# Macaron transformer block: routed expert FFNs around causal grouped-query attention

A Trainium2 kernel in raw Bass, and a series of changes to it. Each change is traced through the code, then its result is given.

The kernel runs a mixture-of-experts FFN over four blocks of 512 tokens, then attention over 16 steps (four key/value groups times four batches, four heads per step), then a second FFN. Each engine has its own queue: PE does matmuls and transposes into PSUM, ACT does the activations and the leading halves of hi/lo operand splits, DVE does products, remainders and norm statistics, Pool does powers, sums and rotary steps, and SP is a further queue. The FFN streams 16 expert chunks per block through the ring `ex_ps`, the four-slot rings `s_ring` and `u_ring`, and the pair `w_ps`; `z`, `zh`, `zl` and `x` are shared by the phases. Order between the queues comes from hand-placed semaphores whose awaited values are computed from block, chunk, step and row numbers, some with a head start such as `SILU0` or `MULT0`.

## The inputs

The reference program's inputs, by name, type and shape:

~~~text
L0_attn_x: float32 [4, 512, 256]
L0_attn_wq: float32 [2048, 256]
L0_attn_wk: float32 [512, 256]
L0_attn_wv: float32 [512, 256]
L0_attn_wo: float32 [256, 2048]
L0_attn_key_weights: float32 [16]
L0_ffn_router_w: float32 [256, 8]
L0_ffn_router_b: float32 [8]
L0_ffn_expert_w: float32 [8, 256, 256]
L0_ffn_expert_b: float32 [8, 256]
L0_ffn_proj_w: float32 [256, 256]
L0_ffn_proj_b: float32 [256]
L0_ffn_norm_w: float32 [256]
~~~

## The kernel

This version passes the check below. Parts that the changes do not touch are left out, as marked.

~~~python
from contextlib import ExitStack
import numpy as np
import concourse.bass as bass
from concourse import mybir
F32 = mybir.dt.float32
F32R = mybir.dt.float32r
U32 = mybir.dt.uint32
ALU = mybir.AluOpType
ACT = mybir.ActivationFunctionType
P = 128
D = 256
C = D // P
BATCH, SEQ = 4, 512
TOKENS = BATCH * SEQ
TILES = TOKENS // P
BT = SEQ // P
HEADS, KV, HD = 16, 4, 128
G = HEADS // KV
NR = G + 1
E = 8
LN_EPS = 1e-5
RMS_EPS = 1e-6
QKV = (G + 2) * HD
GW = C * QKV + G * D
COLS = C * E + C * D + E * C
ROWS = 2 * D + 2 * E + HEADS
BIG = 1e30
ROPE_BASE = 10000.0
# ... lines 29 to 34 left out
def ffn_phase(nc, tag, d, shared, step_sems, passed, first, split, out):
    x, ident, z, zh, zl, e_raw, wa_hi, wa_lo, cosT, sinT, ga, gb, gc, vT = shared
    raw_done, vt_done, wb_in, swap_in = step_sems
    with ExitStack() as ctx:
        def sb(name, shape, dt=F32):
            return ctx.enter_context(nc.sbuf_tensor(f"{tag}_{name}", shape, dt))
        def ps(name, shape):
            return ctx.enter_context(nc.psum_tensor(f"{tag}_{name}", shape, F32))
        def sem(name):
            return ctx.enter_context(nc.semaphore(f"{tag}_{name}"))
# ... lines 45 to 100 left out
        RING = len(ex_ps)
# ... lines 102 to 104 left out
        SUMS = (1, 2, 3, 5, 7)
        ACC = C * len(SUMS)
        PAIRS = C * 2
        GATE = 20
        LAST = BATCH - 1
# ... lines 110 to 170 left out
        def _(pool):
# ... lines 172 to 175 left out
            pool.tensor_tensor(warm[:, 1], warm[:, 0], mhalf[:], ALU.pow).then_inc(half_set, 1)
            def rstd(j):
                pool.wait_ge(ln_var, j - J0 + 1)
                pool.tensor_tensor(rs[:], ve[:], mhalf[:], ALU.pow).then_inc(rstd_done, 1)
# ... lines 180 to 194 left out
            def add_rows(i):
                pool.wait_ge(xn_done, BT * i + BT)
                xb = x[:, bass.ds(i * BT, BT), :]
                pool.tensor_tensor(xb, xb, y[:], ALU.add).then_inc(x_done, 1)
            def body(i, prev, more):
                if more or first:
                    rstd(i + 1)
                if prev:
                    inverse_rms(i - 1)
                if first and not more:
                    scale_queries(i)
                for j, e in enumerate(SUMS if more else SUMS[:-1]):
                    for f in range(C):
                        n = C * e + f
                        if e < 4:
                            pool.wait_ge(mult_done, MULT0 + C * E * i + n + 1)
                        else:
                            pool.wait_ge(pair_done, PAIRS * i + C * (e // 2 - 2) + f + 1)
                        if j > 0:
                            pool.wait_ge(acc_done, ACC * i + C * (j - 1) + f + 1)
                        pool.tensor_tensor(acc[:, f, :], acc[:, f, :], u_ring[n % 4][:], ALU.add).then_inc(acc_done, 1)
                    if e == 3:
                        if first and more:
                            scale_queries(i)
                        if more:
                            residual(i + 1)
                        if prev:
                            add_rows(i - 1)
# ... lines 223 to 236 left out
        def _(dve):
            dve.sem_inc(mult_done, MULT0)
            def norm_stats(j):
                b, k = block_of(j), (j - J0) * BT
                if isinstance(j, int) and j >= BATCH:
                    dve.wait_ge(x_done, X0 + b + 1)
                for t in range(BT):
                    dve.bn_stats(st[:, t, :], x[:, bass.ds(b * BT + t, 1), :]).then_inc(ln_stats, 1)
                dve.wait_ge(ln_stats, k + BT).then_inc(passed, 1)
                for t in range(BT):
                    dve.bn_aggr(mv[:, t, :], st[:, t, :]).then_inc(ln_aggr, 1)
                dve.wait_ge(ln_aggr, k + BT)
                dve.tensor_scalar(ve[:], mv[:, :, 1], LN_EPS, None, ALU.add).then_inc(ln_var, 1)
            def norm_rows(j):
                b = block_of(j)
                dve.wait_ge(rstd_done, j - J0 + 1)
                if isinstance(j, int) and j > BATCH:
                    dve.wait_ge(tz_done, C * j)
                elif not isinstance(j, int) or j > 0:
                    dve.wait_ge(zres_done, j)
                for t in range(BT):
                    dve.tensor_scalar(z[:, t, :], x[:, bass.ds(b * BT + t, 1), :], mv[:, t, 0:1], rs[:, t:t + 1],
                                      ALU.subtract, ALU.mult).then_inc(z_done, 1)
            def z_rest(j):
                for c in range(C):
                    dve.wait_ge(zhi_done, C * (j - J0) + c + 1)
                    to = bass.ds(block_of(j) * SEQ, SEQ)
                    dve.tensor_tensor(zl[:, c, to], t_ps[c][:], zh[:, c, to].bitcast(F32), ALU.subtract).then_inc(zlo_done, 1)
            def gating(j):
                g = GATE * j
# ... lines 267 to 275 left out
                dve.wait_ge(gate, g + 6)
                dve.tensor_tensor(gap[:].unsqueeze(2), top[:, :, 0:1], top[:, :, 1:2], ALU.subtract).then_inc(gap_done, 1)
                for t in range(BT):
                    dve.max_index(topi[:, t, :], top[:, t, :], lg[:, t, :]).then_inc(gate, 1)
# ... lines 280 to 296 left out
                dve.tensor_copy(fw[:, :, 0:E], full_hi[:].bitcast(F32)).then_inc(gate, 1)
                dve.tensor_tensor(fw[:, :, E:2 * E], full[:], full_hi[:].bitcast(F32), ALU.subtract).then_inc(fw_done, 1)
            def expert_rest(e):
                dve.wait_ge(e_hi_done, e + 1)
                dve.tensor_tensor(e_lo[:, e, :], e_raw[:, e, :], e_hi[:, e, :].bitcast(F32), ALU.subtract).then_inc(e_lo_done, 1)
            def sum_rest(i):
                for f in range(C):
                    dve.wait_ge(chi_done, C * i + f + 1)
                    dve.tensor_tensor(cl[:, f, :], acc[:, f, :], ch[:, f, :].bitcast(F32), ALU.subtract).then_inc(clo_done, 1)
            def add_residual(i, u):
                if u == 0:
                    dve.wait_ge(x_done, X0 + i)
                    dve.wait_ge(zres_done, i + 1)
                dve.wait_ge(y_done, 2 * i + u + 1)
                dve.tensor_tensor(y[:, 2 * u:2 * u + 2, :], w_ps[u][:].rearrange("p (t d) -> p t d", t=2),
                                  zres[:, bass.ds((i % 2) * BT + 2 * u, 2), :], ALU.add).then_inc(yadd_done, 1)
            def mean_square(i):
                dve.wait_ge(sq_done, BT * i + BT)
                dve.tensor_scalar(ms[:], ss[:], 1.0 / D, RMS_EPS, ALU.mult, ALU.add).then_inc(rms, 1)
            def scale_rows(i):
                dve.wait_ge(rr_done, i + 1)
                for t in range(BT):
                    dve.scalar_tensor_tensor(out=y[:, t, :], in0=y[:, t, :], scalar=rr[:, t:t + 1], in1=n_w,
                                             op0=ALU.mult, op1=ALU.mult).then_inc(xn_done, 1)
            def group_rest(i, half):
                part = slice(half * GW // 2, (half + 1) * GW // 2)
                dve.wait_ge(a_hi_done, 2 * i + half + 1)
                dve.tensor_tensor(a_lo[:, part], a_raw[:, part], a_hi[:, part].bitcast(F32), ALU.subtract).then_inc(a_lo_done, 1)
            def body(i, prev, more):
                gating(i)
                if prev:
                    sum_rest(i - 1)
                else:
                    for e in range(E // 2, E):
                        expert_rest(e)
                    dve.wait_ge(e_hi_done, E + 1)
                    dve.tensor_tensor(p_lo[:], p_raw, p_hi[:].bitcast(F32), ALU.subtract).then_inc(p_split, 1)
                if more or first:
                    norm_stats(i + 1)
                if prev:
                    add_residual(i - 1, 0)
                    add_residual(i - 1, 1)
                group_at = (E - 2, E - 1) if more else (2, 3)
                for e in range(E):
                    for f in range(C):
                        n = C * e + f
                        dve.wait_ge(silu_done, SILU0 + C * E * i + n + 1)
                        if f == 0:
                            dve.wait_ge(sel_done, E * i + e + 1)
                        if e in (3, 4, 5, 7):
                            dve.wait_ge(acc_done, ACC * i + C * (3 if e == 7 else e - 3) + f + 1)
                        if e == 6:
                            dve.wait_ge(pair_done, PAIRS * i + f + 1)
                        to = acc[:, f, :] if e == 0 else u_ring[n % 4][:]
                        dve.tensor_tensor(to, s_ring[n % 4][:], w_ps[e % 2][:], ALU.mult).then_inc(mult_done, 1)
                    if e == 0 and prev:
                        mean_square(i - 1)
                    if e == 0 and (more or first):
                        norm_rows(i + 1)
                    if e == 2 and prev:
                        scale_rows(i - 1)
                    if e == 4 and (more or first):
                        z_rest(i + 1)
                    if e in (5, 7):
                        dve.wait_ge(mult_done, MULT0 + C * E * i + C * e + C)
                        for f in range(C):
                            even, odd = u_ring[(C * (e - 1) + f) % 4], u_ring[(C * e + f) % 4]
                            dve.tensor_tensor(odd[:], odd[:], even[:], ALU.add).then_inc(pair_done, 1)
                    if first and e in group_at:
                        group_rest(i, group_at.index(e))
                if not more:
                    dve.wait_ge(pair_done, PAIRS * i + PAIRS)
                    dve.wait_ge(acc_done, ACC * i + ACC - C)
                    for f in range(C):
                        dve.tensor_tensor(acc[:, f, :], acc[:, f, :], u_ring[(C * (E - 1) + f) % 4][:], ALU.add).then_inc(acc_done, 1)
            if not first:
                expert_rest(0)
            dve.memset(fw[:], 0.0).then_inc(setup, 1)
            dve.memset(r_hl[:].bitcast(F32), 0.0).then_inc(setup, 1)
            dve.memset(r_h0[:].bitcast(F32), 0.0).then_inc(setup, 1)
            if first:
                dve.wait_ge(x_in[0], 16)
                norm_stats(0)
            dve.wait_ge(cols_in, 16)
            dve.wait_ge(setup, 3)
            dve.tensor_copy(r_hl[:, :, 0:E], r_raw).then_inc(r_split, 1)
            dve.tensor_copy(r_h0[:, :, 0:E], r_raw).then_inc(r_split, 1)
            dve.wait_ge(r_split, 2)
            dve.tensor_tensor(r_hl[:, :, E:2 * E], r_raw, r_hl[:, :, 0:E].bitcast(F32), ALU.subtract).then_inc(r_split, 1)
            if first:
                norm_rows(0)
                z_rest(0)
            for e in range(0 if first else 1, E // 2):
                expert_rest(e)
            dve.wait_ge(pick_in, 16)
            dve.tensor_copy(pick[:], pick_raw).then_inc(pick_done, 1)
# ... lines 393 to 405 left out
            if first:
                norm_stats(BATCH + 1)
            add_residual(LAST, 0)
            if first:
                norm_rows(BATCH + 1)
            add_residual(LAST, 1)
            for u in range(2):
# ... lines 413 to 426 left out
        def _(act):
            act.sem_inc(silu_done, SILU0)
            def z_lead(j):
                for c in range(C):
                    act.wait_ge(tz_done, C * (j - J0) + c + 1)
                    act.activation(zh[:, c, bass.ds(block_of(j) * SEQ, SEQ)], t_ps[c][:], ACT.Copy).then_inc(zhi_done, 1)
            def logits_out(j):
                act.wait_ge(rout_done, j + 1)
                act.activation(rT[:], t_ps[0][0:2 * E, :], ACT.Copy).then_inc(rT_done, 1)
            def half_tanh(j):
                act.wait_ge(gap_done, j + 1)
                act.activation(th[:], gap[:], ACT.Tanh, scale=0.5).then_inc(tanh_done, 1)
            def weights_out(j):
                act.wait_ge(tw_done, j + 1)
                act.activation(wT[:], t_ps[0][0:2 * E, :], ACT.Copy).then_inc(wT_done, 1)
            def expert_lead(e):
                if first:
                    act.wait_ge(e_in[e], 16)
                act.activation(e_hi[:, e, :], e_raw[:, e, :], ACT.Copy).then_inc(e_hi_done, 1)
            def silu(i, e):
                for f in range(C):
                    n = C * e + f
                    act.wait_ge(ex_done, C * E * i + n + 1)
                    act.wait_ge(mult_done, C * E * i + n + 1)
                    act.activation(s_ring[n % 4][:], ex_ps[n % RING][:], ACT.Silu,
                                   bias=e_bias[:, n:n + 1]).then_inc(silu_done, 1)
            def sum_lead(i):
                for f in range(C):
                    act.wait_ge(acc_done, ACC * i + ACC - C + f + 1)
                    act.activation(ch[:, f, :], acc[:, f, :], ACT.Copy).then_inc(chi_done, 1)
            def squares(i):
                for t in range(BT):
                    act.wait_ge(yadd_done, 2 * i + t // 2 + 1)
                    act.activation(sq[:, t, :], y[:, t, :], ACT.Square, accum_out=ss[:, t:t + 1]).then_inc(sq_done, 1)
# ... lines 461 to 467 left out
            def step_out(k):
                act.wait_ge(ex_done, C * E * BATCH + k + 1)
                if k < NR:
                    if k == 0:
                        act.wait_ge(a_lo_done, C * KV)
                    act.activation(raw[k], ex_ps[k % RING][:], ACT.Copy).then_inc(raw_done, 1)
                else:
                    act.activation(vT[:], ex_ps[k % RING][:], ACT.Copy).then_inc(vt_done, 1)
            def body(i, prev, more):
                if first or prev:
                    logits_out(i)
                silu(i, 0)
                if not (first or prev):
                    logits_out(i)
                silu(i, 1)
                half_tanh(i)
                if prev:
                    sum_lead(i - 1)
                else:
                    for e in range(E // 2, E):
                        expert_lead(e)
                    act.activation(p_hi[:], p_raw, ACT.Copy).then_inc(e_hi_done, 1)
                weights_out(i)
                if prev:
                    squares(i - 1)
                group_at = (E - 3, E - 2) if more else (2, 3)
                for e in range(2, E):
                    silu(i, e)
                    if e == 4 and (more or first):
                        z_lead(i + 1)
                    if first and e in group_at:
                        group_lead(i, group_at.index(e))
            if not first:
                expert_lead(0)
            act.wait_ge(half_set, 2)
            act.activation(warm[:, 2], warm[:, 0], ACT.Silu).then_inc(half_set, 1)
            if first:
                z_lead(0)
            for e in range(0 if first else 1, E // 2):
                expert_lead(e)
            act.wait_ge(cols_in, 16)
            body(0, False, True)
# ... lines 510 to 515 left out
            sum_lead(LAST)
            squares(LAST)
            if first:
                z_lead(BATCH + 1)
# ... lines 520 to 522 left out
        def _(pe):
# ... lines 524 to 531 left out
            def router(j):
                if first or not (isinstance(j, int) and j == 0):
                    pe.wait_ge(zlo_done, C * (j - J0) + C)
                b = bass.ds(j * SEQ, SEQ)
                for c in range(C):
                    pe.matmul(t_ps[0][:], r_hl[:, c, :], zh[:, c, b], start=(c == 0), stop=False)
                    r = pe.matmul(t_ps[0][:], r_h0[:, c, :], zl[:, c, b], start=False, stop=(c == C - 1))
                r.then_inc(rout_done, 1)
            def logits_back(j):
                pe.wait_ge(rT_done, j + 1).then_inc(passed, 1)
                for t in range(BT):
                    r = pe.transpose(t_ps[1][:, t * 2 * E:(t + 1) * 2 * E], rT[:, t * P:(t + 1) * P], ident[0:2 * E, 0:2 * E])
                r.then_inc(tb_done, 1)
            def weights_T(j):
                pe.wait_ge(fw_done, j + 1)
                for t in range(BT):
                    r = pe.transpose(t_ps[0][:, t * P:(t + 1) * P], fw[:, t, :], ident[:])
                r.then_inc(tw_done, 1)
            def expert(i, e):
                if isinstance(i, int) and i == 0:
                    pe.wait_ge(e_lo_done, e + 1)
                for f in range(C):
                    n = C * e + f
                    pe.wait_ge(silu_done, C * E * i + n + 1)
                    bank = ex_ps[n % RING][:]
                    b = bass.ds(i * SEQ, SEQ)
                    for c in range(C):
                        w = slice(c * D + f * P, c * D + (f + 1) * P)
                        pe.matmul(bank, e_hi[:, e, w], zh[:, c, b], start=(c == 0), stop=False)
                        pe.matmul(bank, e_hi[:, e, w], zl[:, c, b], start=False, stop=False)
                        r = pe.matmul(bank, e_lo[:, e, w], zh[:, c, b], start=False, stop=(c == C - 1))
                    r.then_inc(ex_done, 1)
            def select(i, e, prev):
                if e == 0:
                    pe.wait_ge(wT_done, i + 1)
                if e < 2 and prev:
                    pe.wait_ge(yadd_done, 2 * (i - 1) + e + 1)
                if e >= 2:
                    pe.wait_ge(mult_done, MULT0 + C * E * i + C * (e - 1))
                pe.matmul(w_ps[e % 2][:], pick[:, e, :], wT[:], start=True, stop=True).then_inc(sel_done, 1)
            def project(i):
                if isinstance(i, int) and i == LAST:
                    pe.wait_ge(mult_done, MULT0 + C * E * BATCH)
                pe.wait_ge(clo_done, C * i + C)
                for u in range(2):
                    for t in range(2):
                        tok = slice((2 * u + t) * P, (2 * u + t + 1) * P)
                        o = w_ps[u][:, t * D:(t + 1) * D]
                        for f in range(C):
                            pe.matmul(o, ch[:, f, tok], p_hi[:, f, :], start=(f == 0), stop=False)
                            pe.matmul(o, ch[:, f, tok], p_lo[:, f, :], start=False, stop=False)
                            r = pe.matmul(o, cl[:, f, tok], p_hi[:, f, :], start=False, stop=(f == C - 1))
                    r.then_inc(y_done, 1)
            def step_project(k):
                if k < RING:
                    pe.wait_ge(silu_done, C * E * BATCH + k + 1)
                else:
                    pe.wait_ge(raw_done, k - RING + 1)
                (hi, lo), w = ((wa_hi, wa_lo), k) if k < 2 else (wb, k - 2)
                w = slice(w * HD, (w + 1) * HD)
                for c in range(C):
# ... lines 593 to 596 left out
            def body(i, prev, more):
                if first or prev:
                    router(i)
                    expert(i, 0)
                    logits_back(i)
                    expert(i, 1)
                else:
                    expert(i, 0)
                    pe.wait_ge(r_split, 3)
                    router(i)
                    expert(i, 1)
                    logits_back(i)
                if prev:
                    expert(i, 2)
                weights_T(i)
                if prev:
                    project(i - 1)
                else:
                    pe.wait_ge(pick_done, 1)
                select(i, 0, prev)
                if not prev:
                    expert(i, 2)
                expert(i, 3)
                select(i, 1, prev)
                if more or first:
                    transpose_z(i + 1)
                select(i, 2, prev)
                expert(i, 4)
                select(i, 3, prev)
                expert(i, 5)
                select(i, 4, prev)
                expert(i, 6)
                select(i, 5, prev)
                select(i, 6, prev)
                expert(i, 7)
                select(i, 7, prev)
            if first:
                pe.wait_ge(ident_in, 16)
                transpose_z(0)
                pe.wait_ge(r_split, 3)
            body(0, False, True)
            pe.wait_ge(p_split, 1)
            with pe.Fori(1, LAST) as i:
                body(i, True, True)
# ... lines 641 to 652 left out
def attention_phase(nc, d, shared, step_sems, passed, split):
# ... lines 654 to 656 left out
    with ExitStack() as ctx:
        def sb(name, shape, dt=F32):
            return ctx.enter_context(nc.sbuf_tensor(f"at_{name}", shape, dt))
        def ps(name, shape):
            return ctx.enter_context(nc.psum_tensor(f"at_{name}", shape, F32))
        def sem(name):
            return ctx.enter_context(nc.semaphore(f"at_{name}"))
        STEPS = KV * BATCH
        OFF = [P * (i * (i + 1) // 2) for i in range(BT)]
        TRI = OFF[-1] + BT * P
        QT = (3, 2, 0, 1)
        FILL = (((0, 0, 4 * P),), ((1, 0, 3 * P), (3, 3 * P, P)), ((2, 0, 2 * P),))
        NF = len(FILL)
        FCOL, FLEN = (0, SEQ, 2 * SEQ), (SEQ, SEQ, 2 * P)
# ... lines 671 to 689 left out
        PLACE = {3: (0, 0), 2: (1, 0), 0: (1, 3 * P), 1: (2, 0)}
# ... lines 691 to 699 left out
        NORMS = ((0, BATCH - 2, pj), (1, BATCH - 1, pj), (2, 0, sc[:2]))
        EARLY = 3
# ... lines 702 to 705 left out
        BANK = {K: 0, Q0: 1, V: 0, Q1: 1, VT: 0, Q2: 1, Q3: 1}
        OUT_BANK = (1, 0)
        QFILL = (K, Q0, Q1, Q2, Q3)
        NEXT = (Q1, V, "W0", "W1", Q2, Q3, "K", "Q0", VT)
        BEFORE = 3
        FULL, BASE = len(NEXT), BEFORE + len(NEXT) - 2
        TAIL = BASE + FULL * (STEPS - 3)
# ... lines 713 to 730 left out
        def _(sp):
# ... lines 732 to 739 left out
            FIRST, LATER = slice(0, 2 * HD), slice(2 * HD, QKV)
# ... lines 741 to 756 left out
            with sp.Fori(1, KV - 1) as g:
# ... lines 758 to 760 left out
                swaps(BATCH * g + 3, new_proj=g + 1)
            last = BATCH * (KV - 1)
            swaps(last)
            swaps(last + 1, new_wo=KV - 1)
            with sp.Fori(last + 2, STEPS) as s:
                swaps(s)
        @block.gpsimd
        def _(pool):
            def rest(s, r):
                pool.wait_ge(qh_done, NR * s + r + 1)
                to, lead = ((kl, kh) if r == 0 else (ql, qh))
                k = bass.ds(s % 2, 1) if r == 0 else slice(r - 1, r)
                pool.tensor_tensor(to[:, k, :], rot[r % 2][:].unsqueeze(1), lead[:, k, :].bitcast(F32),
                                   ALU.subtract).then_inc(ql_done, 1)
            def rotate(s, r):
                if r >= 2:
                    pool.wait_ge(ql_done, NR * s + r - 1)
                elif not (isinstance(s, int) and s == 0):
                    pool.wait_ge(ql_done, NR * s)
                pool.wait_ge(raw_done, NR * s + r + 1)
                pool.tensor_tensor(rot[r % 2][:], raw[r], cosT[:], ALU.mult)
                pool.wait_ge(swap_in[r], 32 * s + 32)
                pool.tensor_tensor(swap[r], swap[r], sinT[:], ALU.mult).then_inc(sin_done, 1)
                pool.wait_ge(sin_done, NR * s + r + 1)
                if isinstance(s, int) and s == 0 and r == EARLY:
                    pool.wait_ge(qh_done, EARLY)
                pool.tensor_tensor(rot[r % 2][:], rot[r % 2][:], swap[r], ALU.add).then_inc(sum_done, 1)
            def rstd(k):
                pool.wait_ge(ln_var, k + 1)
                pool.tensor_tensor(rs[:, k], ve[:, k], mhalf[:], ALU.pow).then_inc(rstd_done, 1)
            def rope(s):
                rotate(s, 0)
                for r in range(1, NR):
                    rest(s, r - 1)
                    rotate(s, r)
            pool.memset(mhalf[:], -0.5).then_inc(half_set, 1)
            pool.wait_ge(half_set, 1)
            pool.sem_inc(sin_done, EARLY)
            rotate(0, EARLY)
            pool.wait_ge(ql_done, EARLY)
            for r in range(EARLY + 1, NR):
                rest(0, r - 1)
                rotate(0, r)
            rstd(0)
            rstd(1)
            with pool.Fori(1, STEPS) as s:
                rest(s - 1, NR - 1)
                rope(s)
            rest(STEPS - 1, NR - 1)
            rstd(2)
        @block.vector
        def _(dve):
            dve.sem_inc(wa_in, WA0)
            dve.sem_inc(lo_done, LO0)
            dve.sem_inc(ol_done, OL0)
            def norm_stats(k, b, banks):
                if k == 2:
                    dve.wait_ge(xu_done, 2 * (STEPS - BATCH + b + 1))
                for t in range(BT):
                    dve.bn_stats(st[:, t, :], x[:, b * BT + t, :]).then_inc(ln_stats, 1)
                dve.wait_ge(ln_stats, k * BT + BT)
                for t in range(BT):
                    dve.bn_aggr(mv[:, k, t, :], st[:, t, :]).then_inc(ln_aggr, 1)
                dve.wait_ge(ln_aggr, k * BT + BT)
                dve.tensor_scalar(ve[:, k], mv[:, k, :, 1], LN_EPS, None, ALU.add).then_inc(ln_var, 1)
            def norm_rows(k, b, banks):
                dve.wait_ge(rstd_done, k + 1)
                if k == 1:
                    dve.wait_ge(tz_done, C)
                for t in range(BT):
                    dve.tensor_scalar(z[:, t, :], x[:, b * BT + t, :], mv[:, k, t, 0:1], rs[:, k, t:t + 1],
                                      ALU.subtract, ALU.mult).then_inc(z_done, 1)
            def z_rest(k, b, banks):
                for c in range(C):
                    dve.wait_ge(zhi_done, C * k + c + 1)
                    to = slice(b * SEQ, (b + 1) * SEQ)
                    dve.tensor_tensor(zl[:, c, to], banks[c][:], zh[:, c, to].bitcast(F32), ALU.subtract).then_inc(zlo_done, 1)
            def mask_min(n, h):
                for k, i in enumerate(QT):
# ... lines 840 to 848 left out
            def normalise(n, h):
                dve.wait_ge(ex_done, BT * n + BT)
                dve.reciprocal(inv[h % 2][:], tot[h % 2][:]).then_inc(inv_done, 1)
                dve.wait_ge(inv_done, n + 1)
                for i in range(BT):
                    a = pr[h % 2][:, OFF[i]:OFF[i] + (i + 1) * P]
                    dve.tensor_scalar(a, a, inv[h % 2][:, i:i + 1], None, ALU.mult).then_inc(nm_done, 1)
            def prob_rest(n, h, k):
                dve.wait_ge(hi_done, NF * n + k + 1)
                cols = slice(FCOL[k], FCOL[k] + FLEN[k])
                dve.tensor_tensor(ptl[h % 2][:, cols], pt[(NF * h + k) % 2][:, 0:FLEN[k]], pth[h % 2][:, cols].bitcast(F32),
                                  ALU.subtract).then_inc(lo_done, 1)
            def out_rest(n, h):
                dve.wait_ge(oh_done, n + 1)
                dve.tensor_tensor(ol[:, h, :], o_ps[:], oh[:, h, :].bitcast(F32), ALU.subtract).then_inc(ol_done, 1)
            def value_rest(s):
                dve.wait_ge(vh_done, s + 1)
                dve.tensor_tensor(vl[:].rearrange("p t d -> p (t d)"), pj[BANK[VT]][:],
                                  vh[:].rearrange("p t d -> p (t d)").bitcast(F32), ALU.subtract).then_inc(vl_done, 1)
            def add_output(s, part=0):
                for u in range(2):
                    dve.wait_ge(pj_ready, out_fill(s, u) + 2 * part)
                    xb = x[:, bass.ds((s % BATCH) * BT + 2 * u, 2), :]
                    dve.tensor_tensor(xb, pj[OUT_BANK[u]][:].rearrange("p (t d) -> p t d", t=2), xb, ALU.add).then_inc(xu_done, 1)
            def step(s, first, last):
                for h in range(G):
                    n = G * s + h
                    h1, h2 = (h + 1) % G, (h + 2) % G
                    more1, more2 = not last or h + 1 < G, not last or h + 2 < G
                    if more2:
                        mask_min(n + 2, h2)
                    if more1:
                        prob_rest(n + 1, h1, 0)
                        prob_rest(n + 1, h1, 1)
                    if first and h < 2:
                        norm_rows(*NORMS[h])
                    if last and h == 2:
                        norm_rows(*NORMS[2])
                    if more2:
                        normalise(n + 2, h2)
                    if h == 0 and not first:
                        add_output(s - 1)
                    if last and h == 0:
                        norm_stats(*NORMS[2])
                    if h == G - 1 and last:
                        add_output(s)
                    out_rest(n, h)
                    if h == G - 1 and not last:
                        value_rest(s + 1)
                    if more1:
                        prob_rest(n + 1, h1, 2)
                    if first and h < 2:
                        z_rest(*NORMS[h])
                    if last and h == 2:
                        z_rest(*NORMS[2])
            def early_cos(r):
                dve.wait_ge(raw_done, r + 1)
                dve.tensor_tensor(rot[r % 2][:], raw[r], cosT[:], ALU.mult).then_inc(early, 1)
            def early_sum(r):
                dve.wait_ge(swap_in[r], 32)
                dve.tensor_tensor(swap[r], swap[r], sinT[:], ALU.mult).then_inc(early, 1)
                dve.wait_ge(early, 2 * r + 2)
                dve.tensor_tensor(rot[r % 2][:], rot[r % 2][:], swap[r], ALU.add).then_inc(sum_done, 1)
            def early_rest(r):
                to, lead = (kl[:, 0, :], kh[:, 0, :]) if r == 0 else (ql[:, r - 1, :], qh[:, r - 1, :])
                dve.wait_ge(qh_done, r + 1)
                dve.tensor_tensor(to, rot[r % 2][:], lead.bitcast(F32), ALU.subtract).then_inc(ql_done, 1)
            early_cos(0)
            early_sum(0)
# ... lines 918 to 920 left out
            early_rest(1)
            dve.wait_ge(ql_done, 1)
            early_cos(2)
            early_sum(2)
            early_rest(2)
            dve.wait_ge(mask_in, 16)
            mask_min(0, 0)
            norm_stats(*NORMS[0])
            normalise(0, 0)
            mask_min(1, 1)
            prob_rest(0, 0, 0)
            prob_rest(0, 0, 1)
            norm_stats(*NORMS[1])
            normalise(1, 1)
            prob_rest(0, 0, 2)
# ... lines 936 to 942 left out
        def _(act):
            def z_lead(k, b, banks):
                for c in range(C):
                    act.wait_ge(tz_done, C * k + c + 1)
                    act.activation(zh[:, c, b * SEQ:(b + 1) * SEQ], banks[c][:], ACT.Copy).then_inc(zhi_done, 1)
            def raw_out(s, r):
                if not (isinstance(s, int) and s == 0):
                    act.wait_ge(sum_done, NR * (s - 1) + r + 1)
                act.wait_ge(pj_ready, proj_fill(s, QFILL[r]))
                act.activation(raw[r], pj[BANK[QFILL[r]]][:], ACT.Copy).then_inc(raw_done, 1)
            def rotated_lead(s, r):
                act.wait_ge(sum_done, NR * s + r + 1)
                to = kh[:, bass.ds(s % 2, 1), :] if r == 0 else qh[:, r - 1:r, :]
                act.activation(to, rot[r % 2][:].unsqueeze(1), ACT.Copy).then_inc(qh_done, 1)
            def value_out(s):
                act.wait_ge(pj_ready, proj_fill(s, V))
                act.activation(vT[:], pj[BANK[V]][:], ACT.Copy).then_inc(vt_done, 1)
            def value_lead(s):
                act.wait_ge(pj_ready, proj_fill(s, VT))
                act.activation(vh[:].rearrange("p t d -> p (t d)"), pj[BANK[VT]][:], ACT.Copy).then_inc(vh_done, 1)
            def exps(n, h, tiles=QT):
                for i in tiles:
                    k = QT.index(i)
                    act.wait_ge(mx_done, BT * n + k + 1)
                    if k == 0 and not (isinstance(n, int) and n < 2):
                        act.wait_ge(pt_ready, NF * (n - 1))
                    cols = slice(OFF[i], OFF[i] + (i + 1) * P)
                    act.activation(pr[h % 2][:, cols], sm[h % 2][:, cols], ACT.Exp, bias=low[h % 2][:, i:i + 1],
                                   scale=-1.0, accum_out=tot[h % 2][:, i:i + 1]).then_inc(ex_done, 1)
            def prob_lead(n, h, k):
                act.wait_ge(pt_ready, NF * n + k + 1)
                cols = slice(FCOL[k], FCOL[k] + FLEN[k])
                act.activation(pth[h % 2][:, cols], pt[(NF * h + k) % 2][:, 0:FLEN[k]], ACT.Copy).then_inc(hi_done, 1)
            def out_lead(n, h):
                act.wait_ge(o_ready, n + 1)
                act.activation(oh[:, h, :], o_ps[:], ACT.Copy).then_inc(oh_done, 1)
            def step(s, first, ahead):
                for h in range(G):
                    n = G * s + h
                    h1, h2 = (h + 1) % G, (h + 2) % G
                    more1, more2 = ahead or h + 1 < G, ahead or h + 2 < G
                    if more2:
                        exps(n + 2, h2, QT[:1])
                    if more1:
                        prob_lead(n + 1, h1, 0)
                    if more2:
                        exps(n + 2, h2, QT[1:2])
                    if more1:
                        prob_lead(n + 1, h1, 1)
                    if h == 0 and ahead:
                        raw_out(s + 1, 2)
                        value_out(s + 1)
                    if more2:
                        exps(n + 2, h2, QT[2:])
                    if h in (1, 2) and ahead:
                        raw_out(s + 1, h + 2)
                    if h == G - 1 and ahead == 2:
                        raw_out(s + 2, 0)
                        raw_out(s + 2, 1)
                    if h == 0 and ahead:
                        rotated_lead(s + 1, 0)
                    if h == 0 and ahead and not first:
                        rotated_lead(s + 1, 1)
                    out_lead(n, h)
                    if h == G - 1 and ahead:
                        value_lead(s + 1)
                    if more1:
                        prob_lead(n + 1, h1, 2)
                    if h > 0 and ahead:
                        rotated_lead(s + 1, h + 1)
                    if first and h < 2:
                        z_lead(*NORMS[h])
                    if first and h == 0:
                        rotated_lead(s + 1, 1)
                    if not ahead and h == 2:
                        z_lead(*NORMS[2])
            act.wait_ge(half_set, 1)
            act.activation(warm[:], mhalf[:], ACT.Exp).then_inc(half_set, 1)
            rotated_lead(0, 0)
            rotated_lead(0, 1)
            raw_out(1, 0)
            raw_out(1, 1)
            rotated_lead(0, 2)
            rotated_lead(0, 3)
            exps(0, 0)
            value_lead(0)
            prob_lead(0, 0, 0)
            prob_lead(0, 0, 1)
            rotated_lead(0, 4)
            exps(1, 1)
            prob_lead(0, 0, 2)
            step(0, True, 2)
            with act.Fori(1, STEPS - 2) as s:
                step(s, False, 2)
            step(STEPS - 2, False, 1)
            step(STEPS - 1, False, 0)
        @block.tensor
        def _(pe):
            def transpose_z(k, b, banks):
                pe.wait_ge(z_done, BT * k + BT)
                if k == 0:
                    pe.wait_ge(vt_done, 2)
                if k < 2:
                    pe.wait_ge(raw_done, NR + 3 + k)
# ... lines 1047 to 1052 left out
            def project(s, fill, col):
                b = bass.ds((s % BATCH) * SEQ, SEQ)
                (hi, lo), col = (wa, col) if col < 2 * HD else (wb, col - 2 * HD)
                w = slice(col, col + HD)
                bank = pj[BANK[fill]][:]
                for c in range(C):
                    pe.matmul(bank, hi[:, c, w], zh[:, c, b], start=(c == 0), stop=False)
                    pe.matmul(bank, hi[:, c, w], zl[:, c, b], start=False, stop=False)
                    r = pe.matmul(bank, lo[:, c, w], zh[:, c, b], start=False, stop=(c == C - 1))
                r.then_inc(pj_ready, 1)
            def key(t):
                pe.wait_ge(wa_in, 32 * (t // BATCH) + WA0)
                if isinstance(t, int) and t == 2:
                    pe.wait_ge(vt_done, 2)
                elif not isinstance(t, int) or t > 2:
                    pe.wait_ge(xu_done, 2 * (t - 3) + 2)
                project(t, K, 0)
# ... lines 1070 to 1091 left out
            def scores(n, s, h):
                pe.wait_ge(ql_done, NR * s + h + 2)
                key_row = bass.ds(s % 2, 1)
                for i in QT:
# ... lines 1096 to 1130 left out
            def output(s, heads=range(G)):
                pe.wait_ge(wo_in, 32 * (s // BATCH) + 32)
                pe.wait_ge(ol_done, OL0 + G * s + heads[-1] + 1)
                for u in range(2):
                    if isinstance(s, int) and s == STEPS - 1:
                        pe.wait_ge(xu_done, 2 * (s if heads[0] else s - 1) + u + 1)
                    elif isinstance(s, int) and s == STEPS - 2:
                        if u == 0:
# ... lines 1139 to 1152 left out
                    r.then_inc(pj_ready, 1)
            def step(s, first, ahead):
                for h in range(G):
                    n = G * s + h
                    h1, h2 = (h + 1) % G, (h + 2) % G
                    more1, more2 = ahead or h + 1 < G, ahead or h + 2 < G
                    if more2:
                        scores(n + 2, s if h + 2 < G else s + 1, h2)
                    if more1:
                        transpose_p(n + 1, h1, (0, 1))
                    if h == 0:
                        if ahead:
                            query(s + 1, 1)
                            value(s + 1)
                        if not first:
                            output(s - 1)
                    elif h < G - 1 and ahead:
                        if first:
                            pe.wait_ge(zlo_done, C * h)
                        query(s + 1, h + 1)
                    elif ahead == 2:
                        key(s + 2)
                        query(s + 2, 0)
                    elif h == G - 1 and not ahead:
                        output(s, range(G - 1))
                    weigh(n, s, h)
                    if h == G - 1 and ahead:
                        value_T(s + 1, ahead == 2)
                    if more1:
                        transpose_p(n + 1, h1, (2,))
                    if first and h < 2:
                        transpose_z(*NORMS[h])
                    if not ahead and h == 2:
                        transpose_z(*NORMS[2])
# ... lines 1187 to 1198 left out
def macaron_kernel(nc, d, out):
    with ExitStack() as ctx:
        shared = [ctx.enter_context(nc.sbuf_tensor(name, shape, dt)) for name, shape, dt in (
# ... lines 1202 to 1215 left out
        step_sems = [ctx.enter_context(nc.semaphore(n)) for n in
# ... lines 1217 to 1219 left out
        passed = ctx.enter_context(nc.semaphore("passed"))
        split = nc.dram_tensor("attn_split", [KV, 2, P, GW], F32, kind="Internal").ap()
# ... lines 1222 to 1241 left out
def kernel(**inputs):
# ... lines 1243 to 1265 left out
    d = {k: nc.dram_tensor(f"in_{k}", v.shape, mybir.dt.from_np(v.dtype), kind="ExternalInput").ap() for k, v in arrays.items()}
    out = nc.dram_tensor("out_x", (TOKENS, D), F32, kind="ExternalOutput").ap()
# ... lines 1268 to 1271 left out
~~~

## The check

Each version is built for the chip and then run in the instruction-level simulator with its race detector on. The run must end, and the outputs must be finite and agree with the reference within bounds. A version can fail by a data race (a PSUM bank conflict among them), a semaphore race, a deadlock, NaN or inf, wrong values, a read of memory that it has not written, or a refusal by the build. The simulator fills memory that was never written with NaN and refuses most reads of bytes that still belong to an earlier tile.

## Change 1, to the kernel above

~~~diff
--- before.py
+++ after.py
@@ -323,19 +323,19 @@
                 dve.wait_ge(a_hi_done, 2 * i + half + 1)
                 dve.tensor_tensor(a_lo[:, part], a_raw[:, part], a_hi[:, part].bitcast(F32), ALU.subtract).then_inc(a_lo_done, 1)
             def body(i, prev, more):
+                if not prev:
+                    norm_stats(i + 1)
                 gating(i)
                 if prev:
                     sum_rest(i - 1)
-                else:
-                    for e in range(E // 2, E):
-                        expert_rest(e)
-                    dve.wait_ge(e_hi_done, E + 1)
-                    dve.tensor_tensor(p_lo[:], p_raw, p_hi[:].bitcast(F32), ALU.subtract).then_inc(p_split, 1)
-                if more or first:
-                    norm_stats(i + 1)
-                if prev:
+                    if more or first:
+                        norm_stats(i + 1)
                     add_residual(i - 1, 0)
                     add_residual(i - 1, 1)
+                else:
+                    norm_rows(i + 1)
+                    expert_rest(4)
+                    expert_rest(5)
                 group_at = (E - 2, E - 1) if more else (2, 3)
                 for e in range(E):
                     for f in range(C):
@@ -443,8 +443,8 @@
                 if first:
                     act.wait_ge(e_in[e], 16)
                 act.activation(e_hi[:, e, :], e_raw[:, e, :], ACT.Copy).then_inc(e_hi_done, 1)
-            def silu(i, e):
-                for f in range(C):
+            def silu(i, e, chunks=range(C)):
+                for f in chunks:
                     n = C * e + f
                     act.wait_ge(ex_done, C * E * i + n + 1)
                     act.wait_ge(mult_done, C * E * i + n + 1)
@@ -479,17 +479,22 @@
                 silu(i, 0)
                 if not (first or prev):
                     logits_out(i)
-                silu(i, 1)
-                half_tanh(i)
+                silu(i, 1, (0,))
                 if prev:
+                    silu(i, 1, (1,))
+                    half_tanh(i)
                     sum_lead(i - 1)
+                    weights_out(i)
+                    squares(i - 1)
                 else:
-                    for e in range(E // 2, E):
-                        expert_lead(e)
+                    half_tanh(i)
+                    silu(i, 1, (1,))
+                    expert_lead(4)
+                    expert_lead(5)
+                    weights_out(i)
+                    expert_lead(6)
+                    expert_lead(7)
                     act.activation(p_hi[:], p_raw, ACT.Copy).then_inc(e_hi_done, 1)
-                weights_out(i)
-                if prev:
-                    squares(i - 1)
                 group_at = (E - 3, E - 2) if more else (2, 3)
                 for e in range(2, E):
                     silu(i, e)
@@ -606,16 +611,13 @@
                     router(i)
                     expert(i, 1)
                     logits_back(i)
-                if prev:
-                    expert(i, 2)
+                expert(i, 2)
                 weights_T(i)
                 if prev:
                     project(i - 1)
                 else:
                     pe.wait_ge(pick_done, 1)
                 select(i, 0, prev)
-                if not prev:
-                    expert(i, 2)
                 expert(i, 3)
                 select(i, 1, prev)
                 if more or first:
~~~

In the FFN `body(0)`, the change moves DVE's `norm_stats(1)` ahead of `gating`, rewrites the `not prev` branch with `norm_rows(1)` and two `expert_rest` calls, reorders ACT's leads, and moves PE's `expert(0, 2)` before `weights_T`. Two things are to be checked: whether `z_done` rises once per row tile of each block, and whether `e_lo_done` and `p_split` reach every count that PE awaits.

Each call of `norm_rows` carries four `.then_inc(z_done, 1)`. `norm_rows(0)` brings `z_done` to 4, and the call in the new `else:` branch brings it to 8, which releases PE's `transpose_z(1)`. The line `if e == 0 and (more or first):` still stands with `more` true, so after expert 0's products DVE runs `norm_rows(1)` again. That call waits for `rstd_done` 2 and `zres_done` 1, both already met by the first call. The products' `sel_done` 1 vouches for PE only up to `select(0, 0)`, while `transpose_z(1)` is queued behind `select(0, 1)`. DVE rewrites `z` with nothing ordering it after PE's reads of `z`.

`expert_rest` runs for experts 0 to 5, so `e_lo_done` ends at 6 while `expert(0, 6)` waits for 7, and the printed raise of `p_split` is deleted. This second fault is met later: `expert(0, 6)` stands behind `select(0, 4)`, which waits for expert 2's products, and DVE issues those after the second `norm_rows(1)`.

Verdict: it fails with a data race.

Result: the version failed with a data race.

~~~text
RaceCondition: Single-core race (core 0)
WRITE(z) without proper synchronization with prior op READ(z) which is PE instruction #71, but this WRITE is only synchronized with PE instructions through #57.
Prior Instruction I-1458 :  PE Matmult wait:S[f1_z_done]>=8 out=[dt.float32@f1_t0_set:[[512, 128], [1, 128]]] in=[dt.float32@ident_set:[[128, 128], [1, 128]], dt.float32@z_set:[[1024, 128], [1, 128]]] start_tensor_calc=True stop_tensor_calc=True is_transpose=True tile_size=(128, 128) tile_position=(0, 0) 
[cut]
~~~

## Change 2, to the kernel above

~~~diff
--- before.py
+++ after.py
@@ -797,12 +797,11 @@
             pool.wait_ge(half_set, 1)
             pool.sem_inc(sin_done, EARLY)
             rotate(0, EARLY)
-            pool.wait_ge(ql_done, EARLY)
+            rstd(0)
+            rstd(1)
             for r in range(EARLY + 1, NR):
                 rest(0, r - 1)
                 rotate(0, r)
-            rstd(0)
-            rstd(1)
             with pool.Fori(1, STEPS) as s:
                 rest(s - 1, NR - 1)
                 rope(s)
@@ -880,16 +879,12 @@
                     if more1:
                         prob_rest(n + 1, h1, 0)
                         prob_rest(n + 1, h1, 1)
-                    if first and h < 2:
-                        norm_rows(*NORMS[h])
-                    if last and h == 2:
-                        norm_rows(*NORMS[2])
+                    if first and h == 0:
+                        norm_rows(*NORMS[0])
                     if more2:
                         normalise(n + 2, h2)
                     if h == 0 and not first:
                         add_output(s - 1)
-                    if last and h == 0:
-                        norm_stats(*NORMS[2])
                     if h == G - 1 and last:
                         add_output(s)
                     out_rest(n, h)
@@ -899,6 +894,11 @@
                         prob_rest(n + 1, h1, 2)
                     if first and h < 2:
                         z_rest(*NORMS[h])
+                        if h == 0:
+                            norm_rows(*NORMS[1])
+                    if last and h == 1:
+                        norm_stats(*NORMS[2])
+                        norm_rows(*NORMS[2])
                     if last and h == 2:
                         z_rest(*NORMS[2])
             def early_cos(r):
@@ -1000,8 +1000,8 @@
                         raw_out(s + 2, 0)
                         raw_out(s + 2, 1)
                     if h == 0 and ahead:
-                        rotated_lead(s + 1, 0)
-                    if h == 0 and ahead and not first:
+                        if not first:
+                            rotated_lead(s + 1, 0)
                         rotated_lead(s + 1, 1)
                     out_lead(n, h)
                     if h == G - 1 and ahead:
@@ -1012,8 +1012,6 @@
                         rotated_lead(s + 1, h + 1)
                     if first and h < 2:
                         z_lead(*NORMS[h])
-                    if first and h == 0:
-                        rotated_lead(s + 1, 1)
                     if not ahead and h == 2:
                         z_lead(*NORMS[2])
             act.wait_ge(half_set, 1)
@@ -1031,6 +1029,7 @@
             rotated_lead(0, 4)
             exps(1, 1)
             prob_lead(0, 0, 2)
+            rotated_lead(1, 0)
             step(0, True, 2)
             with act.Fori(1, STEPS - 2) as s:
                 step(s, False, 2)
~~~

The change replaces Pool's early `ql_done` wait with `rstd(0)` and `rstd(1)`, and moves DVE's `norm_rows` and `norm_stats` calls and ACT's `rotated_lead(1, 0)` and `rotated_lead(1, 1)`. Two things are to be checked: whether `rotate(0, 4)` overwrites `rot[0]` only after DVE's `early_rest(2)` has read it, and whether DVE raises `ln_var` to 2 without needing Pool work queued behind `rstd(1)`.

`rotate(0, 4)` rewrites `rot[0]`, which held row 2. Its own wait asks for `ql_done` 3, a count that two early remainders plus Pool's `rest(0, 3)` could also reach. Ahead of both now stands `rstd(0)` with `pool.wait_ge(ln_var, k + 1)`. DVE raises `ln_var` to 1 at the end of `norm_stats(*NORMS[0])`, queued behind `early_rest(2)`. The Trainium skill, "PSUM — Partial Sum Buffer", calls VectorE's queue strict FIFO, so `rstd(0)` puts Pool behind `early_rest(2)`. `rstd(1)` closes it by semaphore as well: its `ln_var` 2 lies behind `mask_min(1, 1)`, which needs `scores` of head 1, and that waits for `ql_done` 3 while Pool's `rest(0, 3)` is still to come.

DVE reaches `norm_stats(*NORMS[1])` through `mask_min` for heads 0 and 1, `normalise(0, 0)` and two `prob_rest` calls. `scores` for those heads waits for `ql_done` 2 and 3, the three early remainders. ACT's `exps(0, 0)`, `prob_lead(0, 0, 0)` and `prob_lead(0, 0, 1)` sit behind `rotated_lead(0, 3)`, whose `sum_done` 4 comes from `rotate(0, 3)`, ahead of `rstd(0)`. `rotated_lead(0, 4)`, which needs `rotate(0, 4)`, is issued after them. So `ln_var` reaches 2. The moved `norm_rows(*NORMS[1])` keeps its `dve.wait_ge(tz_done, C)`, and `rotated_lead(1, 0)` still follows `rotated_lead(0, 4)` and `raw_out(1, 0)`, the ACT work that `rotate(1, 0)` needs.

Verdict: it passes the check.

Result: the version passed the check.

## Change 3, to the kernel above

~~~diff
--- before.py
+++ after.py
@@ -323,19 +323,19 @@
                 dve.wait_ge(a_hi_done, 2 * i + half + 1)
                 dve.tensor_tensor(a_lo[:, part], a_raw[:, part], a_hi[:, part].bitcast(F32), ALU.subtract).then_inc(a_lo_done, 1)
             def body(i, prev, more):
+                if not prev:
+                    norm_stats(i + 1)
                 gating(i)
                 if prev:
                     sum_rest(i - 1)
-                else:
-                    for e in range(E // 2, E):
-                        expert_rest(e)
-                    dve.wait_ge(e_hi_done, E + 1)
-                    dve.tensor_tensor(p_lo[:], p_raw, p_hi[:].bitcast(F32), ALU.subtract).then_inc(p_split, 1)
-                if more or first:
-                    norm_stats(i + 1)
-                if prev:
+                    if more or first:
+                        norm_stats(i + 1)
                     add_residual(i - 1, 0)
                     add_residual(i - 1, 1)
+                else:
+                    norm_rows(i + 1)
+                    expert_rest(4)
+                    expert_rest(5)
                 group_at = (E - 2, E - 1) if more else (2, 3)
                 for e in range(E):
                     for f in range(C):
@@ -351,8 +351,13 @@
                         dve.tensor_tensor(to, s_ring[n % 4][:], w_ps[e % 2][:], ALU.mult).then_inc(mult_done, 1)
                     if e == 0 and prev:
                         mean_square(i - 1)
-                    if e == 0 and (more or first):
+                    if e == 0 and prev and (more or first):
                         norm_rows(i + 1)
+                    if e == 0 and not prev:
+                        expert_rest(6)
+                        expert_rest(7)
+                        dve.wait_ge(e_hi_done, E + 1)
+                        dve.tensor_tensor(p_lo[:], p_raw, p_hi[:].bitcast(F32), ALU.subtract).then_inc(p_split, 1)
                     if e == 2 and prev:
                         scale_rows(i - 1)
                     if e == 4 and (more or first):
@@ -443,8 +448,8 @@
                 if first:
                     act.wait_ge(e_in[e], 16)
                 act.activation(e_hi[:, e, :], e_raw[:, e, :], ACT.Copy).then_inc(e_hi_done, 1)
-            def silu(i, e):
-                for f in range(C):
+            def silu(i, e, chunks=range(C)):
+                for f in chunks:
                     n = C * e + f
                     act.wait_ge(ex_done, C * E * i + n + 1)
                     act.wait_ge(mult_done, C * E * i + n + 1)
@@ -606,16 +611,13 @@
                     router(i)
                     expert(i, 1)
                     logits_back(i)
-                if prev:
-                    expert(i, 2)
+                expert(i, 2)
                 weights_T(i)
                 if prev:
                     project(i - 1)
                 else:
                     pe.wait_ge(pick_done, 1)
                 select(i, 0, prev)
-                if not prev:
-                    expert(i, 2)
                 expert(i, 3)
                 select(i, 1, prev)
                 if more or first:
~~~

In the FFN `body(0)`, the change moves DVE's `norm_stats(1)` and `norm_rows(1)` earlier, defers `expert_rest(6)`, `expert_rest(7)` and the `p_lo` split past expert 0's products, and moves PE's `expert(0, 2)` before `weights_T`. Two things are to be checked: whether `norm_rows(1)` overwrites `z` only after every reader of block 0, and whether `e_lo_done` and `p_split` arrive without a circular wait.

PE reads block 0's `z` in `transpose_z(0)`. ACT's `z_lead(0)` waits for `tz_done` 1 and 2, and DVE's `z_rest(0)`, issued before `body(0)`, waits for `zhi_done` 1 and 2, so DVE enters `body(0)` with the transposes complete. In the second FFN `z_rest(*NORMS[2])` closes the same chain. The use of `z` for `zres` is covered inside `norm_rows` by `dve.wait_ge(zres_done, j)`, here 1. The old call now requires `prev`, so `norm_rows(1)` runs once, after those readers.

`e_lo_done` is 4 before `body(0)` and 6 after `expert_rest(5)`. The deferred work follows expert 0's products, which need `select(0, 0)`. Ahead of that, `expert(0, 2)` needs `e_lo_done` 3 and `silu_done` 6. ACT supplies `SILU0` + 4 before `weights_out(0)`, and the steady body, with the same order, requires `SILU0` to be at least 2. ACT also issues leads 6, 7 and `p_hi` before `weights_out(0)`, so `e_hi_done` is 9 by then. PE asks for 7 behind `select(0, 4)` and for `p_split` after `body(0)`, so no circle forms.

Verdict: it passes the check.

Result: the version passed the check.

## Change 4, to the kernel above

~~~diff
--- before.py
+++ after.py
@@ -606,8 +606,7 @@
                     router(i)
                     expert(i, 1)
                     logits_back(i)
-                if prev:
-                    expert(i, 2)
+                expert(i, 2)
                 weights_T(i)
                 if prev:
                     project(i - 1)
~~~

The change makes the `expert(i, 2)` call that precedes `weights_T` in PE's FFN `body` unconditional, leaving the rest of `body` as it was. Two things are to be checked: whether `ex_done` in `body(0)` counts each expert chunk exactly once, as ACT's `silu` assumes, and whether every write to an `ex_ps` bank is ordered after the `silu` read of that bank's earlier contents.

In `body(0)` `prev` is false. The unconditional call runs `expert(0, 2)` once, and the kept `if not prev:` runs it again after `select(0, 0)`. Each run adds 2 to `ex_done`: 4 after experts 0 and 1, then 6, then 8 while chunks 6 and 7 are still uncomputed, so the body ends at 18 for 16 chunks. ACT's `silu` takes chunk n at `ex_done` n + 1, so the first run's 5 already releases chunk 4.

Both runs write chunk 4 into `ex_ps[4 % RING]` behind a wait for `silu_done` 5. The first run passed that count, so the second passes it without waiting. ACT's read of chunk 4 is queued behind `weights_out(0)`, and PE's second run behind `select(0, 0)`, which `weights_out(0)` also releases. No semaphore makes PE wait for the read, so PE can write the bank while ACT reads it on the same partitions. The Trainium skill, "PSUM — Partial Sum Buffer", says the hardware does not arbitrate two engines on one bank and quadrant.

Verdict: it fails with a data race.

Result: the version failed with a data race.

~~~text
PsumBankConflict: PSUM bank conflict (core 0): Activation READ(f1_ex0) and the earlier PE WRITE(f1_ex0) both use PSUM bank 0, partitions 0-31, and nothing orders them: the earlier instruction is PE instruction #63 and engine Activation is only synchronized with PE instructions through #57. Two engines may not access one 2048-byte PSUM bank within the same 32-partition quadrant at the same time, reads included and whether or not their bytes overlap (here partitions 0-127 on PE and 0-127 on Activation): the bank is one single-ported RAM per partition and the hardware does not arbitrate. On trn2 the NEFF runs to completion and NRT reports TRAINIUM_NC_ERROR_TYPE_PSUM_COLLISION (NRT_EXEC_COMPLETED_WITH_ERR, code 1004), a colliding read can return corrupted data and a colliding Activation or DVE write is mostly dropped; measured for every pairing of a PE write, an Activation read or write and a DVE read or write in one block, clean across quadrants and across banks. Order the two with a semaphore wait, or put them on different banks. (neuron-cc's scheduler fences such pairs, in a pass concourse does not run; Tile serializes the accesses to each PSUM bank.)
[cut]
~~~

## Change 5, on top of change 2

~~~diff
--- before.py
+++ after.py
@@ -797,11 +797,12 @@
             pool.wait_ge(half_set, 1)
             pool.sem_inc(sin_done, EARLY)
             rotate(0, EARLY)
-            rstd(0)
-            rstd(1)
+            pool.wait_ge(ql_done, EARLY)
             for r in range(EARLY + 1, NR):
                 rest(0, r - 1)
                 rotate(0, r)
+            rstd(0)
+            rstd(1)
             with pool.Fori(1, STEPS) as s:
                 rest(s - 1, NR - 1)
                 rope(s)
@@ -1000,9 +1001,9 @@
                         raw_out(s + 2, 0)
                         raw_out(s + 2, 1)
                     if h == 0 and ahead:
+                        rotated_lead(s + 1, 0)
                         if not first:
-                            rotated_lead(s + 1, 0)
-                        rotated_lead(s + 1, 1)
+                            rotated_lead(s + 1, 1)
                     out_lead(n, h)
                     if h == G - 1 and ahead:
                         value_lead(s + 1)
@@ -1012,6 +1013,8 @@
                         rotated_lead(s + 1, h + 1)
                     if first and h < 2:
                         z_lead(*NORMS[h])
+                    if first and h == 0:
+                        rotated_lead(s + 1, 1)
                     if not ahead and h == 2:
                         z_lead(*NORMS[2])
             act.wait_ge(half_set, 1)
@@ -1029,7 +1032,6 @@
             rotated_lead(0, 4)
             exps(1, 1)
             prob_lead(0, 0, 2)
-            rotated_lead(1, 0)
             step(0, True, 2)
             with act.Fori(1, STEPS - 2) as s:
                 step(s, False, 2)
~~~

The change returns Pool's early `ql_done` wait, the `rstd(0)` and `rstd(1)` calls and ACT's `rotated_lead` calls to their former places, keeping the moved DVE norm calls. Two things are to be checked: whether `norm_rows(*NORMS[1])`, behind `z_rest(*NORMS[0])`, overwrites `z` only after its transposes, and whether `rstd(0)` behind `rotate(0, 4)` can finish without DVE work queued behind `norm_rows(*NORMS[0])`.

PE's `transpose_z(*NORMS[0])` reads the first `z` rows at the end of head 0 in `step(0)`. It waits for `z_done` 4, `vt_done` 2 and `raw_done` 8; ACT's `value_out(1)` and `raw_out(1, 2)` raise the last two ahead of `z_lead(*NORMS[0])`. That lead waits for `tz_done` 1 and 2, and `z_rest(*NORMS[0])` waits for its `zhi_done` 1 and 2. `norm_rows(*NORMS[1])` comes next on DVE and itself holds `dve.wait_ge(tz_done, C)`. Its `mv` and `rs` are indexed by `k`, so `z` is the only buffer reused, and it is overwritten after the transposes.

Pool waits for `ql_done` 3, the three early remainders. `rest(0, 3)` needs `qh_done` 4 from `rotated_lead(0, 3)`, which itself needs `sum_done` 4 from `rotate(0, 3)`. `rotate(0, 4)` needs `raw_done` 5, stored by the first FFN's `step_out`, then `swap_in[4]` 32 and its own `sin_done` 5. `rstd(0)` needs `ln_var` 1 from `norm_stats(*NORMS[0])`. All DVE work in this chain lies before `step(0)`, and `norm_rows(*NORMS[0])` lies inside it, so `rstd_done` 1 arrives.

Verdict: it passes the check.

Result: the version passed the check.

## Change 6, on top of change 2

~~~diff
--- before.py
+++ after.py
@@ -606,16 +606,13 @@
                     router(i)
                     expert(i, 1)
                     logits_back(i)
-                if prev:
-                    expert(i, 2)
+                expert(i, 2)
                 weights_T(i)
                 if prev:
                     project(i - 1)
                 else:
                     pe.wait_ge(pick_done, 1)
                 select(i, 0, prev)
-                if not prev:
-                    expert(i, 2)
                 expert(i, 3)
                 select(i, 1, prev)
                 if more or first:
@@ -797,11 +794,12 @@
             pool.wait_ge(half_set, 1)
             pool.sem_inc(sin_done, EARLY)
             rotate(0, EARLY)
-            rstd(0)
-            rstd(1)
+            pool.wait_ge(ql_done, EARLY)
             for r in range(EARLY + 1, NR):
                 rest(0, r - 1)
                 rotate(0, r)
+            rstd(0)
+            rstd(1)
             with pool.Fori(1, STEPS) as s:
                 rest(s - 1, NR - 1)
                 rope(s)
~~~

The change issues PE's `expert(0, 2)` before `weights_T` in the FFN `body(0)`, and puts Pool's early `ql_done` wait back, with `rstd(0)` and `rstd(1)` after `rotate(0, 4)`. Two things are to be checked: whether `expert(0, 2)` gets its `ex_ps` banks and `e_lo` without needing `weights_T`, and whether `rotated_lead(1, 0)`, ahead of ACT's `step(0, True, 2)`, gets its `sum_done` count.

`expert(0, 2)` waits for `e_lo_done` 3, and DVE issues `expert_rest` for experts 0 to 3 before `body(0)`. For chunks 4 and 5 it waits for `silu_done` 5 and 6. ACT adds `SILU0` at its start and four counts in `silu(0, 0)` and `silu(0, 1)`, both ahead of `weights_out(0)`. The unchanged steady body already has `expert(i, 2)` before `weights_T(i)` with those same relative counts, so `SILU0` is at least 2 and `SILU0` + 4 covers 6. One call per body remains, so `ex_done` still counts each chunk once, and neither chunk's bank depends on `weights_T`.

`rotated_lead(1, 0)` waits for `sum_done` 6, raised by `rotate(1, 0)`. Pool reaches it through `rotate(0, 4)`, then `rstd(0)` and `rstd(1)`, whose `ln_var` 1 and 2 come from DVE's prologue. Up to `ln_var` 2 that prologue takes from ACT `rotated_lead(0, 0)` to `rotated_lead(0, 2)`, `exps(0, 0)`, `prob_lead(0, 0, 0)` and `prob_lead(0, 0, 1)`, all ahead of `rotated_lead(0, 4)`. Next, `rest(0, 4)` needs `qh_done` 5 from `rotated_lead(0, 4)`, and `rotate(1, 0)` needs `ql_done` 5 and `raw_done` 6 from `raw_out(1, 0)`. Every ACT supplier stands ahead of the waiting lead.

Verdict: it passes the check.

Result: the version passed the check.
